# A change to a kernel

A Trainium2 kernel in raw Bass. Each change is traced through the code before it is run; then its result is given, and at the end why.

## The inputs

From the reference program:

~~~python
kernel_name = 'mk_seq_postln_d1_jaxref_r4_90f761'
_drawn_inputs = setup_inputs
def setup_inputs(seed: int=0):
    np.random.seed(seed)
    _w = jnp.asarray
    def _L0_attn_setup():
        import jax, jax.numpy as jnp
        import numpy as np
        NUM_HEADS = 16
        ATT_WINDOW = 128
        GLOBAL_SIZE = 64
        key = jax.random.key(seed)
        ks = jax.random.split(key, 10)
        B, S, HID = (1, 512, 256)
        w = lambda k: jax.random.normal(k, (HID, HID), jnp.float32) * 0.02
        b = lambda k: jax.random.normal(k, (HID,), jnp.float32) * 0.02
        return {'x': jax.random.normal(ks[0], (B, S, HID), jnp.float32), 'wq': w(ks[1]), 'bq': b(ks[2]), 'wk': w(ks[3]), 'bk': b(ks[4]), 'wv': w(ks[5]), 'bv': b(ks[6]), 'wo': w(ks[7]), 'bo': b(ks[8])}
    _L0_attn_in = _L0_attn_setup()
    def _L0_ffn_setup():
        import jax, jax.numpy as jnp
        import numpy as np
        B, T, D, E, H = (8, 512, 256, 8, 64)
        LN_EPS = 1e-05
        key = jax.random.key(seed)
        ks = jax.random.split(key, 4)
        return {'x': jax.random.normal(ks[0], (B, T, D), dtype=jnp.float32), 'Wg': jax.random.normal(ks[1], (E, D), dtype=jnp.float32) * 0.02, 'ln_scale': jnp.ones((E, D), dtype=jnp.float32), 'ln_bias': jnp.zeros((E, D), dtype=jnp.float32), 'W1': jax.random.normal(ks[2], (E, D, H), dtype=jnp.float32) * 0.02, 'b1': jnp.zeros((E, H), dtype=jnp.float32), 'W2': jax.random.normal(ks[3], (E, H, D), dtype=jnp.float32) * 0.02, 'b2': jnp.zeros((E, D), dtype=jnp.float32)}
    _L0_ffn_in = _L0_ffn_setup()
    _d = {'L0_attn_x': _L0_attn_in['x'], 'L0_attn_wq': _L0_attn_in['wq'], 'L0_attn_bq': _L0_attn_in['bq'], 'L0_attn_wk': _L0_attn_in['wk'], 'L0_attn_bk': _L0_attn_in['bk'], 'L0_attn_wv': _L0_attn_in['wv'], 'L0_attn_bv': _L0_attn_in['bv'], 'L0_attn_wo': _L0_attn_in['wo'], 'L0_attn_bo': _L0_attn_in['bo'], 'L0_ffn_Wg': _L0_ffn_in['Wg'], 'L0_ffn_ln_scale': _L0_ffn_in['ln_scale'], 'L0_ffn_ln_bias': _L0_ffn_in['ln_bias'], 'L0_ffn_W1': _L0_ffn_in['W1'], 'L0_ffn_b1': _L0_ffn_in['b1'], 'L0_ffn_W2': _L0_ffn_in['W2'], 'L0_ffn_b2': _L0_ffn_in['b2']}
    _x0 = _d['L0_attn_x']
    _d['L0_attn_x'] = jax.random.normal(jax.random.fold_in(jax.random.key(seed), 1), (2, 2048, 256), dtype=_x0.dtype)
    del _x0
    return _d
def setup_inputs(seed=0):
    import zlib
    import numpy as np
    out = dict(_drawn_inputs(seed))
    spreads = {'L0_ffn_ln_scale': (1.0, 0.6),
     'L0_ffn_ln_bias': (0.0, 2.0),
     'L0_ffn_b1': (0.0, 0.8),
     'L0_ffn_b2': (0.0, 0.1)}
    factors = {'L0_attn_wq': 8.0,
     'L0_attn_bq': 8.0,
     'L0_attn_wk': 8.0,
     'L0_attn_bk': 40.745,
     'L0_attn_wv': 8.0,
     'L0_attn_bv': 4.929,
     'L0_attn_wo': 5.678,
     'L0_attn_bo': 5.328}
    for name, (base, spread) in spreads.items():
        noise = np.random.default_rng([zlib.crc32(name.encode()), seed]).standard_normal(out[name].shape)
        drawn = base * np.exp(spread * noise) if base else spread * noise
        out[name] = jnp.asarray(drawn.astype(out[name].dtype))
    for name, factor in factors.items():
        out[name] = (out[name] * factor).astype(out[name].dtype)
    return out
~~~

## The kernel

This version passes the check below. Parts that the changes do not touch are left out, as marked.

~~~python
import concourse.bass as bass
from concourse import mybir
from contextlib import ExitStack
def windowed_attention_then_top1_experts(
    nc: bass.Bass,
    x_dram: bass.AP,
    wq_dram: bass.AP,
    bq_dram: bass.AP,
    wk_dram: bass.AP,
    bk_dram: bass.AP,
    wv_dram: bass.AP,
    bv_dram: bass.AP,
# ... lines 13 to 22 left out
):
# ... lines 24 to 30 left out
    P = 128
    B, S, HID = x_dram.shape
# ... lines 33 to 39 left out
    WPB = S // WINDOW
    KC = HID // P
# ... lines 42 to 49 left out
    CUT = -1.0e30
    EXPERTS, _, EH = w1_dram.shape
    FC = EXPERTS * EH // P
    EPC = P // EH
    EPS = 1e-5
    TG = 4
    NG = NW // TG
    NVEC = 3 * EXPERTS + 3
    GT = TG * P
    RSQRT_SEED = float(0x5F3759DF)
    NEWTON = 3
    NEWTON_STEPS = 2 + 3 * NEWTON
    FACTOR_STEPS = 5 + 2 * NEWTON_STEPS
    ctx = ExitStack()
    with ctx:
        def sb(name, shape, dt=fp32):
            return ctx.enter_context(nc.sbuf_tensor(name, shape, dt))
        def sem(name):
            return ctx.enter_context(nc.semaphore(name))
        with ExitStack() as first:
            def early_sb(name, shape, dt=fp32):
                return first.enter_context(nc.sbuf_tensor(name, shape, dt))
            w_raw = early_sb("w_raw", [P, 4, KC, HID])
            shifted = early_sb("shifted", [P, UNITS, HPU * P])
            probs = early_sb("probs", [P, UNITS, HPU * P])
            xg = early_sb("xg", [P, HID])
            xgT = early_sb("xgT", [P, KC, P])
# ... lines 77 to 82 stand in the diff
        x_part = [sb(f"x_part{i}", [P, KC, P], fp32r) for i in range(2)]
        wv_part = [sb(f"wv_part{i}", [P, KC, HID], fp32r) for i in range(2)]
        wo_part = [sb(f"wo_part{i}", [P, KC, HID], fp32r) for i in range(2)]
        rows = sb("rows", [P, NW * HID])
        wT = sb("wT", [P, 4, KC, HID])
        bv_wide = sb("bv_wide", [P, KC, P])
        out_bias = sb("out_bias", [P, HID])
        ident = sb("ident", [P, P])
        ident_b = sb("ident_b", [P, P], bf16)
        pid = sb("pid", [P, 1], i32)
        pbits = sb("pbits", [P, 4], i32)
# ... lines 94 to 104 left out
        xsumT = sb("xsumT", [P, B, KC, P])
        v_all = sb("v_all", [P, B * NV])
        with ExitStack() as attention_only:
            xs = attention_only.enter_context(nc.sbuf_tensor("xs", [P, 2, HID], fp32))
            xT = attention_only.enter_context(nc.sbuf_tensor("xT", [P, 2, KC, P], fp32))
            table = attention_only.enter_context(nc.sbuf_tensor("table", [P, NW * EXW], fp32))
            q_part = [attention_only.enter_context(nc.sbuf_tensor(f"q_part{i}", [P, 2, KC, 2, P], fp32r)) for i in range(2)]
            k_part = [attention_only.enter_context(nc.sbuf_tensor(f"k_part{i}", [P, 2, KC, QUADS, P], fp32r)) for i in range(2)]
        w2 = sb("w2", [P, FC, HID])
        hm_part = [sb(f"hm_part{i}", [P, 2, FC, GT], fp32r) for i in range(2)]
# ... lines 115 to 121 stand in the diff
        va = sb("va", [P, 2, HEADS * VP])
        pvT = sb("pvT_t", [P, 512])
        row_max = sb("row_max_t", [P, 2, HEADS])
        guard = sb("guard_t", [P, 2, HEADS])
        dg, pg, vg = shifted, probs, va[:, 1, :]
        e_arg = sb("e_arg_t", [P, 2, 2 * HEADS])
        e_val = sb("e_val_t", [P, 2, 2 * HEADS])
        rest = sb("rest_t", [P, 2, NV])
        gl = sb("gl_t", [P, NV])
        num = sb("num_t", [P, 2, NV])
        rden = sb("rden_t", [P, 2, HEADS])
# ... lines 133 to 142 left out
        nt = sb("newton_t", [P, NW])
        nx = sb("newton_x", [P, NW])
        vec_rows = sb("vec_rows", [NVEC, HID])
        vecT = sb("vecT", [P, KC, NVEC])
        bq_col, bk_col, bv_col = (vecT[:, :, 3 * EXPERTS + i] for i in range(3))
        b1_rows = sb("b1_rows", [FC, P])
        w1 = sb("w1", [P, KC, EXPERTS, EH])
        b1 = sb("b1", [P, FC])
        b1s = sb("b1s", [P, FC])
        b2_f = attn[0:3 * EXPERTS, 0, :]
# ... lines 153 to 160 stand in the diff
        w1s = xh[:].rearrange("p t n -> p (t n)").rearrange("p (c n) -> p c n", c=KC)
        xhT = xsum[:, 0, :].rearrange("p (b c n) -> p b c n", b=2, c=KC)
        gate = sb("gate", [P, KC, VP])
        zT = sb("zT", [P, P])
        zmax = sb("zmax", [P, 2, TG])
        hit = sb("hit", [P, TG, EXPERTS])
        onehot = sb("onehot", [P, TG, 3, EXPERTS], bf16)
        hT = xsum[:, 1, :].rearrange("p (f n) -> p f n", f=FC)
        ystat = sb("ystat", [P, 2, TG, 2])
        yrs = sb("yrs", [P, 2, TG])
# ... lines 171 to 173 left out
        ps = ctx.enter_context(nc.psum_tensor("ps", [P, 8, 512], fp32))
        ps_score = [ps[:, 0, :], ps[:, 1, :]]
        ps_dT = [ps[:, 2, :], ps[:, 3, :]]
        ps_xq = ps[:, 4, :]
        ps_kv = ps[:, 5, :]
        ps_rao = ps[:, 6, :]
        ps_pv = ps[:, 7, :]
        def batch_bank(b):
            return ps_dT[0] if b == 0 else ps_pv
        def group_banks(n):
            return (ps[:, 0, :], ps[:, 1, :], ps[:, 4, :]) if isinstance(n, int) and n == 0 else (ps[:, 6, :], ps[:, 6, :], ps[:, 7, :])
# ... lines 185 to 198 left out
        def need(eng, s, count):
            if not isinstance(count, int) or count > 0:
                eng.wait_ge(s, count)
# ... lines 202 to 205 left out
        pool_const = sem("pool_const")
# ... lines 207 to 293 left out
        ln_ready = sem("ln_ready")
        xh_ready = sem("xh_ready")
        xhT_in_psum = sem("xhT_in_psum")
        xhT_ready = sem("xhT_ready")
        high_ready = sem("high_ready")
        low_ready = sem("low_ready")
        zT_in_psum = sem("zT_in_psum")
        zT_ready = sem("zT_ready")
        z_in_psum = sem("z_in_psum")
        route_step = sem("route_step")
        onehot_ready = sem("onehot_ready")
# ... lines 305 to 313 stand in the diff
        w2_low_ready = sem("w2_low_ready")
        y_in_psum = sem("y_in_psum")
        ysum_ready = sem("ysum_ready")
        ybn_ready = sem("ybn_ready")
        ystat_ready = sem("ystat_ready")
        y_newton = sem("y_newton")
        yrs_ready = sem("yrs_ready")
        y_centred = sem("y_centred")
        yout_ready = sem("yout_ready")
        last_out_ready = sem("last_out_ready")
        stored = [sem("stored0"), sem("stored1")]
# ... lines 325 to 351 left out
        def _(sp):
# ... lines 353 to 355 left out
            def step(t, p, steady=False):
# ... lines 357 to 359 left out
                if not steady and t == NW - 1:
                    sp.wait_ge(v_in_psum, NW)
                    sp.wait_ge(x_low_ready, NW)
                    sp.dma_start(w2[:], w2_dram.rearrange("(c e) h d -> (e h) c d", e=EPC)).then_inc(ld_w2, 16)
# ... lines 364 to 369 left out
            for i in range(8):
                k = NW // 8
                sp.dma_start(rows_v[:, i * k:(i + 1) * k, :], x_w[:, i * k:(i + 1) * k, :]).then_inc(ld_x[i], 16)
                if i == 3:
                    sp.dma_start(out_bias[:], bo_dram.rearrange("(a n) -> a n", a=1).broadcast_to([P, HID])).then_inc(ld_bo, 16)
                    for k in range(3):
                        sp.dma_start(b2_f[EXPERTS * k:EXPERTS * (k + 1), :], b2_dram).then_inc(ld_b, 16)
# ... lines 377 to 397 left out
                        sp.wait_ge(last_out_ready, j + 1)
                        sp.dma_start(out_t[:, (n - 2) * TG:(n - 1) * TG, :][:, half, :], yout[:, p, half, :]).then_inc(stored[p], 16)
                elif live_group(n - 2, steady):
                    sp.wait_ge(yout_ready, n - 1)
                    sp.dma_start(out_t[:, bass.ds((n - 2) * TG, TG), :], yout[:, p, :, :]).then_inc(stored[p], 16)
            expert_steps(sp, step)
            sp.wait_ge(stored[0], 16 * (NG // 2))
            sp.wait_ge(stored[1], 16 * (NG // 2 + 1))
        @block.gpsimd
        def _(pool):
# ... lines 408 to 426 stand in the diff
                return pool.tensor_tensor(q_part[1][:, slot], qf[:], q_part[0][:, slot].bitcast(fp32), ALU.subtract)
            for part in k_part:
                pool.memset(part[:, 0].bitcast(fp32), 0.0).then_inc(k_zero[0], 1)
            def sum_windows(b):
                for i in range(4):
                    pool.wait_ge(ld_x[4 * b + i], 16)
                n = WPB // 2 * HID
                base = b * WPB * HID
                pool.tensor_tensor(xsum[:, b, 0:n], rows[:, base:base + n], rows[:, base + n:base + 2 * n],
                                   ALU.add).then_inc(pool_step, 1)
                k = 1
                while n > HID:
                    n //= 2
                    pool.wait_ge(pool_step, 4 * b + k)
                    done = pool.tensor_tensor(xsum[:, b, 0:n], xsum[:, b, 0:n], xsum[:, b, n:2 * n], ALU.add)
# ... lines 442 to 447 left out
            def take_low(n, p, pair):
                half = slice(pair * 2 * P, (pair + 1) * 2 * P)
                need(pool, h_in_psum, 4 * (n - 1))
                pool.wait_ge(high_ready, 2 * n + pair + 1)
                pool.tensor_tensor(xh_part[1][:, p, :, half], xhT[:, p, :, half], xh_part[0][:, p, :, half].bitcast(fp32),
                                   ALU.subtract).then_inc(low_ready, 1)
            def step(t, p, steady=False):
                nxt, cur, prev, pp = (live(t + k, steady) for k in (1, 0, -1, -2))
                def cut(u):
                    pool.wait_ge(shifted_ready, 4 * t + u + 1)
                    part = shifted[:, u, :].rearrange("p (h j) -> p h j", j=P)[:, :, 0:P:STRIDE]
                    pool.tensor_tensor(part, part, cut_cols[:], ALU.add).then_inc(cut_ready, 1)
# ... lines 460 to 463 left out
                if cur:
                    cut(0)
                if prev:
# ... lines 467 to 472 left out
                    pool.tensor_tensor(r, r, e[:, 0:HEADS].unsqueeze(2).broadcast_to([P, HEADS, VA]),
                                       ALU.mult).then_inc(rest_step, 1)
                    pool.tensor_tensor(wide(gl[:]), wide(table[:, bass.ds((t - 1) * EXW, NV)]),
                                       e[:, HEADS:2 * HEADS].unsqueeze(2).broadcast_to([P, HEADS, VA]),
                                       ALU.mult).then_inc(rest_step, 1)
                    pool.wait_ge(rest_step, 3 * t - 1)
                    pool.tensor_tensor(rest[:, 1 - p, :], rest[:, 1 - p, :], gl[:], ALU.add).then_inc(rest_step, 1)
                if cur:
# ... lines 481 to 485 left out
                if pp:
# ... lines 487 to 489 left out
                    pool.tensor_tensor(biased[:, p, :], row(rows, t - 2, HID), out_bias[:], ALU.add).then_inc(biased_ready, 1)
# ... lines 491 to 494 left out
                if cur:
# ... lines 496 to 500 left out
                if cur:
# ... lines 502 to 507 left out
                if prev:
                    need(pool, aT_in_psum, t - 2)
                    pool.wait_ge(rden_ready, t)
                    pool.tensor_tensor(attn[:, 1 - p, :].rearrange("p (h e) -> p h e", e=DH),
                                       wide(num[:, 1 - p, :])[:, :, 0:DH],
                                       rden[:, 1 - p, :].unsqueeze(2).broadcast_to([P, HEADS, DH]),
                                       ALU.mult).then_inc(attn_ready, 1)
# ... lines 515 to 523 left out
            def step(n, p, steady=False):
# ... lines 525 to 530 left out
                for c in range(2):
                    if live_group(n, steady):
                        pool.wait_ge(hm_high_ready, 4 * n + c + 1)
                        pool.tensor_tensor(hm_part[1][:, p, c, :], hT[:, c, :], hm_part[0][:, p, c, :].bitcast(fp32),
# ... lines 535 to 537 left out
                if pp:
                    pool.wait_ge(y_centred, n - 1)
                    pool.wait_ge(yrs_ready, n - 1)
                    pool.tensor_tensor(yout[:, p, :, :], yout[:, p, :, :],
                                       yrs[:, p, :].unsqueeze(2).broadcast_to([P, TG, HID]), ALU.mult).then_inc(yout_ready, 1)
            expert_steps(pool, step)
        @block.scalar
        def _(act):
            for i, src in enumerate((wg_dram, ln_scale_dram, ln_bias_dram)):
                act.dma_start(vec_rows[EXPERTS * i:EXPERTS * (i + 1), :], src).then_inc(ld_gate, 16)
            for i, src in enumerate((bq_dram, bk_dram, bv_dram)):
                act.dma_start(vec_rows[3 * EXPERTS + i:3 * EXPERTS + i + 1, :],
                              src.rearrange("(a n) -> a n", a=1)).then_inc(ld_gate, 16)
            act.dma_start(b1_rows[:], b1_dram.rearrange("(c e) h -> c (e h)", e=EPC)).then_inc(ld_gate, 16)
            act.wait_ge(pool_const, 1)
# ... lines 553 to 557 left out
            def key_rows(bank):
                for c in range(KC):
                    last = act.activation(kf[:, c, :], bank[:, c * P:(c + 1) * P], ACT.Identity, bias=bk_col[:, c:c + 1])
# ... lines 561 to 566 left out
            copy(xgT[:].rearrange("p c n -> p (c n)"), ps[:, 5, 0:HID]).then_inc(xgT_ready, 1)
            act.wait_ge(vecT_in_psum, 1)
            copy(b1[:], ps[:, 4, KC * NVEC:KC * NVEC + FC])
            copy(vecT[:].rearrange("p c n -> p (c n)"), ps[:, 4, 0:KC * NVEC]).then_inc(vecT_ready, 1)
            for i in (WV, WO):
                act.wait_ge(wT_in_psum, i + 1)
                copy(wT[:, i, :, :].rearrange("p c n -> p (c n)"), ps[:, i, :]).then_inc(wvo_ready, 1)
            for i, part in enumerate((wv_part, wo_part)):
                act.wait_ge(wvo_ready, i + 1)
                copy(part[0][:], wT[:, WV + i, :, :]).then_inc(wvo_high_ready, 1)
            act.wait_ge(kg_in_psum, 1)
            act.wait_ge(vecT_ready, 1)
            key_rows(ps[:, 7, :]).then_inc(kgf_ready, 1)
            act.wait_ge(kgf_ready, 1)
            act.wait_ge(k_zero[1], 1)
# ... lines 582 to 588 stand in the diff
                act.wait_ge(xsumT_in_psum, b + 1)
                copy(xsumT[:, b, :, :].rearrange("p c n -> p (c n)"), batch_bank(b)[:, 0:HID]).then_inc(xsumT_ready, 1)
            def scale_rows(n, pair):
                for j in (2 * pair, 2 * pair + 1):
                    w = TG * n + j
                    act.activation(xh[:, j, :], row(rows, w, HID), ACT.Copy, scale=rs2[:, bass.ds(w, 1)]).then_inc(xh_ready, 1)
            def evacuate(n, p, pair, more):
                need(act, zT_in_psum, n - 1)
                need(act, low_ready, 2 * (n - 1))
                act.wait_ge(xhT_in_psum, 2 * n + pair + 1)
                act.activation(xhT[:, p, :, pair * 2 * P:(pair + 1) * 2 * P].rearrange("p c (t n) -> p t c n", t=2),
                               group_banks(n)[pair].rearrange("p (t c n) -> p t c n", t=2, c=KC), ACT.Copy).then_inc(xhT_ready, 1)
                if more:
                    scale_rows(n + 1, pair)
            def keep_logits(n):
                need(act, z_in_psum, n)
                act.wait_ge(zT_in_psum, n + 1)
                copy(zT[:], group_banks(n)[2][:, 0:P]).then_inc(zT_ready, 1)
# ... lines 607 to 613 stand in the diff
                def exp(w, u):
                    g = 4 * w + u
                    need(act, pv_in_psum, g - 3)
                    act.wait_ge(dT_in_psum, g + 1)
                    act.activation(probs[:, u, :], ps_dT[u % 2], ACT.Exp).then_inc(probs_ready, 1)
                if not steady and t == NW:
                    evacuate(0, 0, 0, True)
                if prev:
                    exp(t - 1, 2)
                    need(act, rest_step, 3 * (t - 2))
                    act.wait_ge(e_arg_ready, t)
# ... lines 625 to 651 left out
                if cur:
# ... lines 653 to 665 left out
                if not steady and t == NW + 1:
                    act.activation(e_arg[:, 0, 0:HEADS], zeros16[:], ACT.Gelu)
# ... lines 668 to 676 left out
                if cur:
# ... lines 678 to 681 left out
            for u in range(UNITS):
                act.wait_ge(gT_in_psum, u + 1)
                act.activation(pg[:, u, :], ps[:, u, :], ACT.Exp).then_inc(g_probs, 1)
            act.wait_ge(g_pv, 1)
            copy(pvT[:], ps_pv).then_inc(g_pvT_ready, 1)
            keep_xsumT(0)
            act.wait_ge(g_sums_in_psum, 1)
            for c in range(KC):
                last = copy(g_row[:, c * NV // KC:(c + 1) * NV // KC].rearrange("p (u a e) -> p u a e", u=UNITS, a=2),
                            ps_pv.rearrange("p (c a q e) -> p c q a e", c=KC, a=2, q=QUADS)[:, c, :, :, 0:VA])
            last.then_inc(g_sums_ready, 1)
            attention_steps(act, step, first=0)
            def step(n, p, steady=False):
# ... lines 695 to 707 stand in the diff
                        keep_logits(n + 1)
                    if nxt and c == FC - 1:
                        keep_onehot(n + 1, 1 - p)
                    if cur:
                        hidden_high(c)
                if not steady and n == 1:
                    for k in kept:
                        act.wait_ge(k, 16 * (NW // 2))
                    act.wait_ge(ln_ready, 2)
            act.wait_ge(ffn_w_ready, 1)
            expert_steps(act, step)
        @block.vector
        def _(dve):
            count = [0]
            def link(ins):
# ... lines 723 to 729 stand in the diff
            link(dve.tensor_scalar(pbits[:, 3:4], pid[:], STRIDE - 1, None, ALU.bitwise_and))
            link(dve.tensor_scalar(cbits[:], cid[:], 2, None, ALU.logical_shift_right))
            dve.tensor_copy(pvals[:], pbits[:])
            link(dve.tensor_copy(cvals[:], cbits[:]))
            dve.tensor_scalar(q_scale[:, 0, :], pvals[:, 0:1].broadcast_to([P, P]), 0.0, SCALE, ALU.is_equal, ALU.mult)
            link(dve.tensor_scalar(q_scale[:, 1, :], pvals[:, 0:1].broadcast_to([P, P]), float(DH), SCALE, ALU.is_equal, ALU.mult))
            for i in (WQ, WK):
                dve.wait_ge(wT_in_psum, i + 1)
                dve.tensor_copy(wT[:, i, :, :].rearrange("p c n -> p (c n)"), ps[:, i, :]).then_inc(wqk_ready, 1)
            for part in k_part:
                last = dve.memset(part[:, 1].bitcast(fp32), 0.0)
            last.then_inc(k_zero[1], 1)
            for b in range(B):
                mine, other = (slice(k * GLOBALS, (k + 1) * GLOBALS) for k in (b, 1 - b))
                dve.memset(dg[mine, :, :].rearrange("p u (h j) -> p (u h) j", j=P)[:, :, other], CUT)
            dve.tensor_scalar(g_factor[:], cvals[:], pvals[:, 1:2], 1.0, ALU.is_equal, ALU.add)
            dve.tensor_scalar(is_glob[:], pvals[:, 3:4], 0.0, None, ALU.is_equal)
            link(dve.memset(zero_w[:], 1.0))
            link(dve.scalar_tensor_tensor(zero_w[:, 0:P:STRIDE], zero_w[:, 0:P:STRIDE], is_glob[:],
                                          zero_w[:, 0:P:STRIDE], ALU.subtract, ALU.mult))
            dve.tensor_scalar(neg_zero_w[:], zero_w[:], -1.0, None, ALU.mult)
            dve.tensor_scalar(cut_cols[:].rearrange("p h g -> p (h g)"), is_glob[:].broadcast_to([P, HPU * GPW]), CUT, None, ALU.mult)
            for b in range(B):
                dve.tensor_scalar(wide(v_all[:, b * NV:(b + 1) * NV])[:, :, DH], is_glob[:].broadcast_to([P, HEADS]),
                                  float(-GLOBALS), float(S), ALU.mult, ALU.add)
# ... lines 755 to 759 left out
            dve.tensor_copy(gate[:, :, 0:EXPERTS], vecT[:, :, 0:EXPERTS])
            dve.tensor_copy(bv_wide[:], bv_col.unsqueeze(2).broadcast_to([P, KC, P])).then_inc(consts_ready, 1)
            dve.wait_ge(consts_ready, 1)
            def queries(c, bank):
                return dve.scalar_tensor_tensor(qf[:, c, :, :], bank[:, c * P:(c + 1) * P].unsqueeze(1).broadcast_to([P, 2, P]),
                                                bq_col[:, c:c + 1], q_scale[:], ALU.add, ALU.mult)
# ... lines 766 to 769 left out
            for c in range(KC):
                last = queries(c, ps[:, 6, :])
# ... lines 772 to 780 left out
            def scale(u):
                dve.wait_ge(gs_in_psum, u + 1)
                for b in range(B):
                    factor = g_factor[b * GLOBALS:(b + 1) * GLOBALS, b * GLOBALS:(b + 1) * GLOBALS]
                    last = dve.tensor_tensor(in_batch(b, dg[:, u, :]), in_batch(b, ps[:, u, :]),
                                             factor.unsqueeze(1).broadcast_to([GLOBALS, HPU, GLOBALS]), ALU.mult)
# ... lines 787 to 800 left out
            def newton_of(k, x, y, t):
                if k == 0:
                    return dve.tensor_scalar(t.bitcast(i32), x.bitcast(i32), 1, None, ALU.logical_shift_right)
                if k == 1:
                    return dve.tensor_scalar(y.bitcast(i32), t.bitcast(i32), -1.0, RSQRT_SEED, ALU.mult, ALU.add)
                if k % 3 == 2:
                    return dve.scalar_tensor_tensor(t, y, -0.5, y, ALU.mult, ALU.mult)
                if k % 3 == 0:
                    return dve.tensor_tensor(t, t, x, ALU.mult)
                return dve.scalar_tensor_tensor(y, t, 1.5, y, ALU.add, ALU.mult)
            def factors(first, end, k0, k1):
# ... lines 812 to 814 left out
                for k in range(k0, k1):
                    if k == 0:
                        dve.wait_ge(moments_ready, end)
                        last = dve.tensor_scalar(nx[:, part], var, EPS, None, ALU.add)
# ... lines 819 to 822 left out
                    if k == n + 1:
                        last = dve.tensor_tensor(var1[:, part], r, r, ALU.mult)
                    if k == n + 2:
                        last = dve.tensor_tensor(var1[:, part], var1[:, part], var, ALU.mult)
                    if k == n + 3:
                        last = dve.tensor_scalar(var1[:, part], var1[:, part], EPS, None, ALU.add)
                    if n + 4 <= k < FACTOR_STEPS - 1:
                        last = newton_of(k - n - 4, var1[:, part], rs2[:, part], nt[:, part])
                    if k == FACTOR_STEPS - 1:
                        last = dve.tensor_tensor(rs2[:, part], r, rs2[:, part], ALU.mult)
# ... lines 833 to 837 left out
            def take_high(n, p, pair):
                half = slice(pair * 2 * P, (pair + 1) * 2 * P)
                need(dve, h_in_psum, 4 * (n - 1))
                need(dve, low_ready, 2 * (n - 1))
                dve.wait_ge(xhT_ready, 2 * n + pair + 1)
                dve.tensor_copy(xh_part[0][:, p, :, half], xhT[:, p, :, half]).then_inc(high_ready, 1)
            ROUTE_STEPS = 5
            EARLY_SLOTS = 7
            def route(k, n):
                z = group_banks(n)[2][:, P:2 * P].rearrange("p (t e) -> p t e", e=VP)[:, :, 0:EXPERTS]
# ... lines 848 to 850 left out
                if k == 1:
                    dve.tensor_tensor(hit[:], z, zmax[:, 0, :].unsqueeze(2).broadcast_to([P, TG, EXPERTS]),
                                      ALU.is_equal).then_inc(route_step, 1)
                if k == 2:
                    dve.tensor_tensor(hit[:], hit[:], rank[:].unsqueeze(1).broadcast_to([P, TG, EXPERTS]),
                                      ALU.mult).then_inc(route_step, 1)
                if k == 3:
                    dve.tensor_reduce(zmax[:, 1, :], hit[:], op=ALU.max, axis=AX.X).then_inc(route_step, 1)
                if k == 4:
                    dve.tensor_tensor(onehot[:], hit[:].unsqueeze(2).broadcast_to([P, TG, 3, EXPERTS]),
                                      zmax[:, 1, :].unsqueeze(2).unsqueeze(2).broadcast_to([P, TG, 3, EXPERTS]),
# ... lines 862 to 877 left out
            def step(t, p, steady=False):
                nxt, cur, prev, pp = (live(t + k, steady) for k in (1, 0, -1, -2))
# ... lines 880 to 895 left out
                def numerator():
# ... lines 897 to 900 left out
                    for c in range(KC):
                        half = slice(c * NV // KC, (c + 1) * NV // KC)
                        view = num[:, 1 - p, half].rearrange("p (u a e) -> p u a e", u=UNITS, a=2)
                        last = dve.tensor_tensor(view, sums[:, c, :, :, 0:VA],
                                                 rest[:, 1 - p, half].rearrange("p (u a e) -> p u a e", u=UNITS, a=2), ALU.add)
# ... lines 906 to 910 left out
                def early(slot):
                    k = EARLY_SLOTS * (t - LOOP_A[1]) + slot if not steady else -1
                    if cur and 0 <= k < FACTOR_STEPS:
                        factors(0, EARLY, k, k + 1)
                if cur:
# ... lines 916 to 919 left out
                    dve.tensor_tensor(rest[:, p, :], ps_rao[:, 0:NV], v_all[:, bass.ds(t // WPB * NV, NV)],
                                      ALU.add).then_inc(rest_ready, 1)
# ... lines 922 to 944 left out
                if cur:
# ... lines 946 to 948 left out
                if cur:
# ... lines 950 to 954 left out
                if cur:
# ... lines 956 to 959 left out
                if cur:
# ... lines 961 to 967 left out
                if not steady and t == NW + 1:
                    dve.wait_ge(pv_in_psum, 4 * NW)
                    dve.wait_ge(high_ready, 2)
                    for pair in range(2):
                        half = slice(pair * 2 * P, (pair + 1) * 2 * P)
                        dve.tensor_tensor(xh_part[1][:, 0, :, half], xhT[:, 0, :, half], xh_part[0][:, 0, :, half].bitcast(fp32),
                                          ALU.subtract).then_inc(low_ready, 1)
                    dve.wait_ge(b1_in_psum, 1)
                    for k in range(EPC):
                        part = slice(k * EH, (k + 1) * EH)
                        last = dve.tensor_tensor(b1s[part, :], ps[part, 0, k:EPC * FC:EPC], b1[part, :], ALU.add)
                    last.then_inc(ffn_w_ready, 1)
                if pp:
# ... lines 981 to 983 left out
                    dve.tensor_tensor(residual[:, p, :], ps_rao[:, 0:HID], biased[:, p, :], ALU.add).then_inc(residual_ready, 1)
# ... lines 985 to 989 left out
                if cur:
# ... lines 991 to 994 left out
                if cur:
# ... lines 996 to 998 left out
                if cur:
# ... lines 1000 to 1011 left out
            for c in range(KC):
                last = dve.tensor_tensor(w1s[:, c, :].rearrange("p (e h) -> p e h", h=EH), w1[:, c, :, :],
                                         vecT[:, c, EXPERTS:2 * EXPERTS].unsqueeze(2).broadcast_to([P, EXPERTS, EH]), ALU.mult)
            link(last)
            high, low = w1_part
            link(dve.tensor_copy(high[:], w1s))
            dve.tensor_tensor(low[:], w1s, high[:].bitcast(fp32), ALU.subtract)
            dve.wait_ge(ld_b, 48)
            dve.tensor_scalar(b2_sel[:, 0:1], pvals[:, 1:2], 1.5, None, ALU.is_le)
            dve.tensor_scalar(b2_sel[:, 2:3], pvals[:, 1:2], 3.5, None, ALU.is_ge)
            link(dve.tensor_copy(b2_h[:, 0, :], b2_f))
            link(dve.tensor_tensor(b2_t[0], b2_f, b2_h[:, 0, :], ALU.subtract))
            link(dve.tensor_copy(b2_h[:, 1, :], b2_t[0]))
            link(dve.tensor_tensor(b2_t[1], b2_t[0], b2_h[:, 1, :], ALU.subtract))
            link(dve.tensor_tensor(b2_sel[:, 1:2], b2_sel[:, 0:1], b2_sel[:, 2:3], ALU.add))
            link(dve.tensor_scalar(b2_sel[:, 1:2], b2_sel[:, 1:2], -1.0, 1.0, ALU.mult, ALU.add))
# ... lines 1028 to 1034 stand in the diff
            dve.tensor_tensor(out_bias[:], ps_pv[:, 0:HID], out_bias[:], ALU.add).then_inc(out_bias_ready, 1)
            dve.wait_ge(vall_ready, 1)
            dve.wait_ge(guards_in_table, 16)
            attention_steps(dve, step, first=0)
            last = (NW - 1) % 2
            dve.wait_ge(residual_ready, NW)
            dve.bn_stats(bn6[:, 0, :], residual[:, last, :]).then_inc(bn_ready, 1)
            dve.wait_ge(bn_ready, NW)
            dve.bn_aggr(mean_var[:, last, :], bn6[:, 0, :]).then_inc(stats_ready, 1)
            dve.wait_ge(stats_ready, NW)
            dve.tensor_copy(row(stats, NW - 1, 2), mean_var[:, last, :]).then_inc(moments_ready, 1)
            for k in kept:
                dve.wait_ge(k, 16 * (EARLY // 2))
            def step(n, p, steady=False):
                nxt, cur, prev, pp = (live_group(n + k, steady) for k in (1, 0, -1, -2))
                y = yrs[:, p, :]
                def newton(k):
                    at = NEWTON_STEPS * (n - 2)
                    if k == 0:
                        dve.wait_ge(ystat_ready, n - 1)
                        last = dve.tensor_scalar(yvar[:], ystat[:, p, :, 1], EPS, None, ALU.add)
# ... lines 1056 to 1066 left out
                def finish(j):
# ... lines 1068 to 1071 left out
                    dve.scalar_tensor_tensor(ysum[:, 1 - p, j, :], row(rows, w, HID), rs1[:, bass.ds(w, 1)],
                                             ps[:, 4 + j % 2, 0:HID], ALU.mult, ALU.add).then_inc(ysum_ready, 1)
                    newtons(3 * j, 3 * j + 2)
                    dve.wait_ge(ysum_ready, w + 1)
                    dve.bn_stats(bn6[:, j, :], ysum[:, 1 - p, j, :]).then_inc(ybn_ready, 1)
                def hidden_low(m, pm, c):
                    dve.wait_ge(hm_high_ready, 4 * m + c + 1)
                    dve.tensor_tensor(hm_part[1][:, pm, c, :], hT[:, c, :], hm_part[0][:, pm, c, :].bitcast(fp32),
                                      ALU.subtract).then_inc(hm_low_ready[1], 1)
                for c in range(FC):
                    if prev and c == 0:
# ... lines 1083 to 1092 stand in the diff
                        for k in range(ROUTE_STEPS):
                            route(k, n + 1)
                    if prev:
                        finish(c)
                    elif pp:
                        newtons(3 * c, 3 * c + 2)
                    if prev and c == FC - 1:
                        dve.wait_ge(ybn_ready, 4 * n)
                    newtons(3 * c + 2, 3 * c + 3)
                    if not steady and n == 0:
                        factors(EARLY, NW, c * 7, min(c * 7 + 7, FACTOR_STEPS))
# ... lines 1104 to 1106 left out
                if not steady and n == NG + 1:
                    need(dve, stored[p], 16 * ((n - 2) // 2))
                    dve.wait_ge(yrs_ready, n - 1)
                    for j in range(TG):
                        last = dve.tensor_scalar(yout[:, p, j, :], ysum[:, p, j, :], ystat[:, p, j, 0:1], yrs[:, p, j:j + 1],
                                                 ALU.subtract, ALU.mult)
                        if j % 2:
                            last.then_inc(last_out_ready, 1)
                if prev:
                    for j in range(TG):
                        last = dve.bn_aggr(ystat[:, 1 - p, j, :], bn6[:, j, :])
                    last.then_inc(ystat_ready, 1)
            expert_steps(dve, step)
        @block.tensor
        def _(pe):
            mm = nc.tensor.matmul
            def product(out, lhsT, rhs):
# ... lines 1124 to 1130 stand in the diff
            last.then_inc(xgT_in_psum, 1)
            for i in range(4):
                pe.wait_ge(ld_w[i], 16)
                for oc in range(KC):
                    for ic in range(KC):
                        last = nc.tensor.transpose(ps[:, i, ic * HID + oc * P:ic * HID + (oc + 1) * P],
                                                   w_raw[:, i, oc, ic * P:(ic + 1) * P], ident[:])
                last.then_inc(wT_in_psum, 1)
            pe.wait_ge(ld_gate, 112)
            for c in range(KC):
                last = nc.tensor.transpose(ps[:, 4, c * NVEC:(c + 1) * NVEC],
                                           vec_rows[:, c * P:(c + 1) * P], ident[0:NVEC, 0:NVEC])
            last = nc.tensor.transpose(ps[:, 4, KC * NVEC:KC * NVEC + FC], b1_rows[:], ident[0:FC, 0:FC])
# ... lines 1144 to 1146 left out
            for o in range(KC):
                last = product(ps[:, 7, o * P:(o + 1) * P], lambda c: wT[:, WK, c, o * P:(o + 1) * P], lambda c: xgT[:, c, :])
            last.then_inc(kg_in_psum, 1)
            for o in range(KC):
                last = product(ps[:, 6, o * P:(o + 1) * P], lambda c: wT[:, WQ, c, o * P:(o + 1) * P], lambda c: xgT[:, c, :])
            last.then_inc(qg_in_psum, 1)
            pe.wait_ge(wvo_ready, 2)
            product(ps[:, 4, HID:2 * HID], lambda c: xgT[:, c, :], lambda c: wT[:, WV, c, :]).then_inc(vg_in_psum, 1)
            SPLIT = ((0, 0), (1, 0), (0, 1))
            def split_product(out, rows_part, w_part):
                terms = [(a, b, c) for a, b in SPLIT for c in range(KC)]
                for i, (a, b, c) in enumerate(terms):
                    last = mm(out, rows_part[a][:, c, :], w_part[b][:, c, :], start=(i == 0), stop=(i == len(terms) - 1))
                return last
            def score(bank, slot, u):
                for i, (a, b) in enumerate(SPLIT):
                    last = mm(bank, q_part[a][:, slot, u // 2, u % 2, :], k_part[b][:, slot, u // 2, :, :].rearrange("p q j -> p (q j)"),
                              start=(i == 0), stop=(i == 2))
                return last
            def sum_rows(b):
                pe.wait_ge(pool_step, 4 * (b + 1))
                for c in range(KC):
                    last = mm(batch_bank(b)[:, c * P:(c + 1) * P], xsum[:, b, c * P:(c + 1) * P], zero_w[:], start=True, stop=True)
# ... lines 1170 to 1173 left out
            def window_sums(t, p):
                need(pe, residual_ready, t - 1)
                pe.wait_ge(v_ready, t + 2)
                mm(ps_rao[:, 0:NV], neg_zero_w[:], padded(va[:, 1 - p, :])[:, :, 0:VA], start=True, stop=True).then_inc(r_in_psum, 1)
            def turn_rows(n, pair):
# ... lines 1179 to 1182 left out
                for j in range(2):
                    for k in range(KC):
                        last = nc.tensor.transpose(group_banks(n)[pair][:, (j * KC + k) * P:(j * KC + k + 1) * P],
                                                   xh[:, 2 * pair + j, k * P:(k + 1) * P], ident[:])
                last.then_inc(xhT_in_psum, 1)
            def logits(n, p):
                pe.wait_ge(xhT_ready, 2 * n + 2)
                need(pe, ohT_ready, n)
                for k in range(KC):
                    for j in range(TG):
                        last = mm(group_banks(n)[2][quad(j), 0:P], gate[:, k, :], xhT[:, p, k, j * P:(j + 1) * P],
                                  start=(k == 0), stop=(k == KC - 1), tile_position=(0, 32 * j))
                last.then_inc(zT_in_psum, 1)
            def turn_logits(n):
                pe.wait_ge(zT_ready, n + 1)
                nc.tensor.transpose(group_banks(n)[2][:, P:2 * P], zT[:], ident[:]).then_inc(z_in_psum, 1)
            def turn_onehot(n):
                pe.wait_ge(onehot_ready, n + 1)
                for j in range(TG):
                    last = nc.tensor.transpose(group_banks(n)[2][0:3 * EXPERTS, 2 * P + j * P // 2:2 * P + (j + 1) * P // 2].bitcast(bf16),
                                               onehot[:, j, :, :].rearrange("p r e -> p (r e)"), ident_b[:])
                last.then_inc(ohT_in_psum, 1)
            def step(t, p, steady=False):
                nxt, cur, prev, pp = (live(t + k, steady) for k in (1, 0, -1, -2))
# ... lines 1207 to 1220 left out
                def weigh(w, u, pw):
# ... lines 1222 to 1224 left out
                    for i, h in enumerate(heads_of(u)):
                        last = mm(ps_pv[quad(i), u * P:(u + 1) * P], va[:, pw, h * VP:(h + 1) * VP],
                                  probs[:, u, i * P:(i + 1) * P], start=True, stop=True, tile_position=(0, 32 * i))
                    last.then_inc(pv_in_psum, 1)
                if cur:
# ... lines 1230 to 1244 left out
                if cur:
# ... lines 1246 to 1251 left out
                if not steady and t == NW + 1:
                    pe.wait_ge(ld_w1, 16 * KC)
                    for f in range(FC):
                        last = product(ps[:, 0, f * EPC:(f + 1) * EPC],
                                       lambda c: w1[:, c, f * EPC:(f + 1) * EPC, :].rearrange("p e h -> p (e h)"),
                                       lambda c: vecT[:, c, 2 * EXPERTS + f * EPC:2 * EXPERTS + (f + 1) * EPC])
                    last.then_inc(b1_in_psum, 1)
                if pp:
                    if cur:
# ... lines 1261 to 1277 left out
                if cur:
# ... lines 1279 to 1283 left out
                if cur:
# ... lines 1285 to 1297 left out
                if cur:
# ... lines 1299 to 1314 left out
            for u in range(UNITS):
                score(ps[:, u, :], 1, u).then_inc(gs_in_psum, 1)
# ... lines 1317 to 1319 left out
            for u in range(UNITS):
                pe.wait_ge(gs_shifted, u + 1)
                for i in range(HPU):
                    last = nc.tensor.transpose(ps[:, u, i * P:(i + 1) * P], dg[:, u, i * P:(i + 1) * P], ident[:])
                last.then_inc(gT_in_psum, 1)
            for u in range(UNITS):
                pe.wait_ge(g_probs, u + 1)
                for i, h in enumerate(heads_of(u)):
                    last = mm(ps_pv[quad(i), u * P:(u + 1) * P], vg[:, h * VP:(h + 1) * VP], pg[:, u, i * P:(i + 1) * P],
# ... lines 1329 to 1336 left out
            sum_values(0)
            pe.wait_ge(consts_ready, 1)
            pe.wait_ge(g_sums_ready, 1)
            product(ps_pv[:, 0:HID], lambda c: bv_wide[:, c, :], lambda c: wT[:, WO, c, :]).then_inc(bias_in_psum, 1)
            attention_steps(pe, step, first=0)
            def step(n, p, steady=False):
                nxt, cur, prev = (live_group(n + k, steady) for k in (1, 0, -1))
                for c in range(FC):
                    if cur:
                        if c == 0:
                            if not steady and n == 0:
# ... lines 1348 to 1363 stand in the diff
                        turn_onehot(n + 1)
                    if nxt and c == 2:
                        logits(n + 1, 1 - p)
                        if not prev:
                            turn_logits(n + 1)
                    if prev:
                        w = TG * (n - 1) + c
                        if not steady and n == 1 and c == 0:
                            pe.wait_ge(w2_low_ready, 1)
                        need(pe, ysum_ready, w - 1)
                        y = ps[:, 4 + c % 2, 0:HID]
                        for f in range(FC):
                            if c == 0:
                                pe.wait_ge(hm_low_ready[f // 2], 2 * (n - 1) + f % 2 + 1)
                            for i, (a, b) in enumerate(SPLIT):
                                mm(y, hm_part[a][:, 1 - p, f, c * P:(c + 1) * P], w2_part[b][:, f, :],
                                   start=(f == 0 and i == 0), stop=False)
                        mm(y, ohT[:, 1 - p, c * P:(c + 1) * P], b2_stack[:], start=False, stop=True).then_inc(y_in_psum, 1)
# ... lines 1382 to 1406 left out
~~~

## The check

Each version is built for the chip and then run in the instruction-level simulator with its race detector on. The run must end, and the outputs must be finite and agree with the reference within bounds. A version can fail by a data race, a semaphore race, a deadlock, NaN or inf, wrong values, a read of memory that it has not written, or a refusal by the build. The simulator fills memory that was never written with NaN and refuses most reads of bytes that still belong to an earlier tile.

## Change 1, to the kernel above

~~~diff
--- before.py
+++ after.py
@@ -77,6 +77,7 @@
             cid = early_sb("cid", [P, P], i32)
             cbits = early_sb("cbits", [P, P], i32)
             cvals = early_sb("cvals", [P, P])
+        ohT = sb("ohT", [P, 2, GT], bf16)
         w1_part = [sb(f"w1_part{i}", [P, KC, EXPERTS * EH], fp32r) for i in range(2)]
         xh_part = [sb(f"xh_part{i}", [P, 2, KC, GT], fp32r) for i in range(2)]
         a_part = [sb(f"a_part{i}", [P, KC, P], fp32r) for i in range(2)]
@@ -115,7 +116,6 @@
         ysum = sb("ysum", [P, 2, TG, HID])
         yout = sb("yout", [P, 2, TG, HID])
         w2_part = [sb(f"w2_part{i}", [P, FC, HID], fp32r) for i in range(2)]
-        ohT = sb("ohT", [3 * EXPERTS, 2, GT], bf16)
         sb("rest_of_k_part", [P, 2 * HID])
         qf = sb("qf", [P, KC, 2, P])
         kf = sb("kf", [P, KC, P])
@@ -153,8 +153,8 @@
         b2_h = sb("b2_h", [3 * EXPERTS, 2, HID], bf16)
         b2_sel = sb("b2_sel", [P, 3])
         b2_t = [residual[0:3 * EXPERTS, 0, :], residual[0:3 * EXPERTS, 1, :], biased[0:3 * EXPERTS, 0, :]]
-        b2_stack = sb("b2_stack", [3 * EXPERTS, HID], bf16)
-        pick = sb("pick", [3 * EXPERTS, FC, P], bf16)
+        b2_stack = sb("b2_stack", [P, HID], bf16)
+        others_off = sb("others_off", [P, FC, P], bf16)
         rank = sb("rank", [P, EXPERTS])
         rank_i = sb("rank_i", [P, EXPERTS], i32)
         xh = sb("xh", [P, TG, HID])
@@ -305,9 +305,7 @@
         ohT_in_psum = sem("ohT_in_psum")
         ohT_ready = sem("ohT_ready")
         h_in_psum = sem("h_in_psum")
-        mask_in_psum = sem("mask_in_psum")
         h_ready = sem("h_ready")
-        hm_ready = sem("hm_ready")
         hm_high_ready = sem("hm_high_ready")
         hm_low_ready = [sem("hm_low_ready0"), sem("hm_low_ready1")]
         w2_high_ready = sem("w2_high_ready")
@@ -408,19 +406,23 @@
             pool.memset(zeros16[:], 0.0).then_inc(pool_const, 1)
             pool.memset(ident[:], 0.0).then_inc(pool_const, 1)
             pool.memset(ident_b[:], 0.0).then_inc(pool_const, 1)
-            pool.memset(pick[:], 0.0).then_inc(pool_const, 1)
-            pool.wait_ge(pool_const, 4)
+            pool.memset(others_off[:], 0.0).then_inc(pool_const, 1)
+            pool.memset(ohT[:], 0.0).then_inc(pool_const, 1)
+            pool.memset(b2_stack[:], 0.0).then_inc(pool_const, 1)
+            pool.wait_ge(pool_const, 6)
+            pool.memset(others_off[0:EXPERTS], CUT).then_inc(pool_const, 1)
             for m in (ident, ident_b):
                 pool.affine_select(out=m[:], in_=m[:], compare_op=ALU.not_equal, fill=1.0, base=0,
                                    pattern=[[-1, P]], channel_multiplier=1).then_inc(pool_const, 1)
             pool.iota(pid[:], pattern=[[0, 1]], base=0, channel_multiplier=1).then_inc(pool_const, 1)
             pool.iota(cid[:], pattern=[[1, P]], base=0, channel_multiplier=0).then_inc(pool_const, 1)
-            pool.affine_select(out=pick[:].rearrange("r c (k h) -> r c k h", k=EPC), in_=pick[:].rearrange("r c (k h) -> r c k h", k=EPC),
-                               compare_op=ALU.not_equal, fill=1.0, base=0,
+            off = others_off[0:EXPERTS].rearrange("r c (k h) -> r c k h", k=EPC)
+            pool.wait_ge(pool_const, 11)
+            pool.affine_select(out=off, in_=off, compare_op=ALU.not_equal, fill=0.0, base=0,
                                pattern=[[-EPC, FC], [-1, EPC], [0, EH]], channel_multiplier=1).then_inc(pool_const, 1)
             pool.iota(rank_i[:], pattern=[[-1, EXPERTS]], base=EXPERTS, channel_multiplier=0).then_inc(pool_const, 1)
             pool.memset(va[:], 0.0).then_inc(pool_const, 1)
-            pool.wait_ge(pool_const, 11)
+            pool.wait_ge(pool_const, 14)
             pool.memset(padded(va[:].rearrange("p b n -> p (b n)"))[:, :, DH:VA], 1.0).then_inc(pool_const, 1)
             pool.memset(table[:], 0.0).then_inc(table_zero, 1)
             def query_low(slot):
@@ -582,7 +584,7 @@
             key_high(1).then_inc(kg_high_ready, 1)
             act.wait_ge(qgf_ready, 1)
             query_high(1).then_inc(qg_high_ready, 1)
-            act.wait_ge(pool_const, 12)
+            act.wait_ge(pool_const, 15)
             act.wait_ge(vg_in_psum, 1)
             copy(padded(vg)[:, :, 0:DH], ps[:, 4, HID:2 * HID].rearrange("p (h e) -> p h e", e=DH)).then_inc(vg_ready, 1)
             def keep_xsumT(b):
@@ -607,7 +609,7 @@
             def keep_onehot(n, p):
                 need(act, y_in_psum, 4 * (n - 1))
                 act.wait_ge(ohT_in_psum, n + 1)
-                act.activation(ohT[:, p, :], group_banks(n)[2][0:3 * EXPERTS, 2 * P:2 * P + GT // 2].bitcast(bf16),
+                act.activation(ohT[0:3 * EXPERTS, p, :], group_banks(n)[2][0:3 * EXPERTS, 2 * P:2 * P + GT // 2].bitcast(bf16),
                                ACT.Copy).then_inc(ohT_ready, 1)
             def step(t, p, steady=False):
                 nxt, cur, prev, pp = (live(t + k, steady) for k in (1, 0, -1, -2))
@@ -695,13 +697,13 @@
                 nxt, cur, prev = (live_group(n + k, steady) for k in (1, 0, -1))
                 def hidden_high(c):
                     need(act, y_in_psum, 4 * (n - 1))
-                    act.wait_ge(hm_ready, 4 * n + c + 1)
+                    act.wait_ge(h_ready, 4 * n + c + 1)
                     copy(hm_part[0][:, p, c, :], hT[:, c, :]).then_inc(hm_high_ready, 1)
                 for c in range(FC):
                     if cur:
                         need(act, hm_low_ready[c // 2], 2 * (n - 1) + c % 2 + 1)
                         act.wait_ge(h_in_psum, 4 * n + c + 1)
-                        act.activation(hT[:, c, :], ps[:, c % 2, :], ACT.Gelu, bias=b1s[:, c:c + 1]).then_inc(h_ready, 1)
+                        act.activation(hT[:, c, :], ps[:, c, :], ACT.Gelu, bias=b1s[:, c:c + 1]).then_inc(h_ready, 1)
                     if nxt and c < 2:
                         evacuate(n + 1, 1 - p, c, live_group(n + 2, steady))
                     if nxt and c == 2:
@@ -723,7 +725,7 @@
                 count[0] += 1
                 ins.then_inc(dve_const, 1)
                 dve.wait_ge(dve_const, count[0])
-            dve.wait_ge(pool_const, 10)
+            dve.wait_ge(pool_const, 13)
             dve.tensor_scalar(pbits[:, 0:1], pid[:], DH, None, ALU.bitwise_and)
             dve.tensor_scalar(pbits[:, 1:2], pid[:], 2, None, ALU.logical_shift_right)
             dve.tensor_scalar(pbits[:, 2:3], pid[:], 6, None, ALU.logical_shift_right)
@@ -1028,7 +1030,7 @@
             rs = slice(0, 3 * EXPERTS)
             link(dve.tensor_scalar(b2_t[2], b2_t[1], b2_sel[rs, 2:3], None, ALU.mult))
             link(dve.scalar_tensor_tensor(b2_t[0], b2_h[:, 1, :], b2_sel[rs, 1:2], b2_t[2], ALU.mult, ALU.add))
-            dve.scalar_tensor_tensor(b2_stack[:], b2_h[:, 0, :], b2_sel[rs, 0:1], b2_t[0], ALU.mult, ALU.add)
+            dve.scalar_tensor_tensor(b2_stack[rs], b2_h[:, 0, :], b2_sel[rs, 0:1], b2_t[0], ALU.mult, ALU.add)
             keep_values(0)
             dve.wait_ge(bias_in_psum, 1)
             dve.wait_ge(ld_bo, 16)
@@ -1083,10 +1085,6 @@
                         hidden_low(n - 1, 1 - p, FC - 1)
                     if cur and c == FC - 1:
                         hidden_low(n, p, FC - 2)
-                    if cur:
-                        dve.wait_ge(h_ready, 4 * n + c + 1)
-                        dve.wait_ge(mask_in_psum, 4 * n + c + 1)
-                        dve.tensor_tensor(hT[:, c, :], ps[:, 2 + c % 2, :], hT[:, c, :], ALU.mult).then_inc(hm_ready, 1)
                     if nxt and c < 2:
                         take_high(n + 1, 1 - p, c)
                     if nxt and c == 2:
@@ -1124,7 +1122,7 @@
                 for c in range(KC):
                     last = mm(out, lhsT(c), rhs(c), start=(c == 0), stop=(c == KC - 1))
                 return last
-            pe.wait_ge(pool_const, 6)
+            pe.wait_ge(pool_const, 9)
             pe.wait_ge(ld_xg, 16)
             for c in range(KC):
                 last = nc.tensor.transpose(ps[:, 5, c * P:(c + 1) * P], xg[:, c * P:(c + 1) * P], ident[:])
@@ -1348,16 +1346,14 @@
                                 pe.wait_ge(ffn_w_ready, 1)
                             pe.wait_ge(high_ready, 2 * n + 2)
                             pe.wait_ge(low_ready, 2 * n + 2)
-                        need(pe, h_ready, 4 * n + c - 1)
+                        need(pe, h_ready, 4 * n + c - 3)
                         terms = [(k, a, b) for k in range(KC) for a, b in SPLIT]
                         for i, (k, a, b) in enumerate(terms):
-                            last = mm(ps[:, c % 2, :], w1_part[a][:, k, c * P:(c + 1) * P],
-                                      xh_part[b][:, p, k, :], start=(i == 0), stop=(i == len(terms) - 1))
-                        last.then_inc(h_in_psum, 1)
+                            mm(ps[:, c, :], w1_part[a][:, k, c * P:(c + 1) * P],
+                               xh_part[b][:, p, k, :], start=(i == 0), stop=False)
                         if c == 0:
                             pe.wait_ge(ohT_ready, n + 1)
-                        need(pe, hm_ready, 4 * n + c - 1)
-                        mm(ps[:, 2 + c % 2, :], pick[:, c, :], ohT[:, p, :], start=True, stop=True).then_inc(mask_in_psum, 1)
+                        mm(ps[:, c, :], others_off[:, c, :], ohT[:, p, :], start=False, stop=True).then_inc(h_in_psum, 1)
                     if nxt and c < 2:
                         turn_rows(n + 1, c)
                     if nxt and c == 3:
~~~

### Trace

1. Hunks in order.
- `ohT` moves from after `w2_part` to just after the `first` block. Its shape goes from [3 * EXPERTS, 2, GT] to [P, 2, GT], bf16.
- `b2_stack` grows to P partitions. `pick` becomes `others_off`, [P, FC, P] bf16.
- Semaphores `mask_in_psum` and `hm_ready` go.
- Pool setup has new memsets (`others_off`, `ohT`, `b2_stack`, the CUT rows), a new affine_select with fill 0.0, and waits of 6, 11 and 14.
- ACT waits for pool_const 15. `keep_onehot` writes rows 0:24 of `ohT`. `hidden_high` waits on `h_ready`. Gelu reads `ps[:, c, :]`.
- DVE waits for 13, writes `b2_stack[rs]`, and loses the mask multiply.
- PE waits for 9. The hidden sums use banks 0 to 3, and the mask matmul joins the same accumulation group.

2. pool_const by hand.
- zeros16 1, ident 2, ident_b 3, others_off 4, ohT 5, b2_stack 6; wait 6.
- CUT rows 7, ident and ident_b selects 8 and 9, pid 10, cid 11; wait 11.
- The off select 12, rank_i 13, va 14; wait 14; va ones 15.
- PE needs both identities, which is 9. DVE needs pid, cid and rank_i, which is 13. ACT needs the va ones, which is 15.
All three counts match. The CUT memset precedes the select that reads it, with `pool.wait_ge(pool_const, 11)` between them.

3. Is the mask arithmetic right? In `others_off[r, c, k*64+h]`, the select tests r - 2c - k. It is zero exactly for expert r = 2c + k, and there 0.0 replaces CUT. A token routed to e adds 0 to the columns of e and -1e30 to all other columns, and Gelu of that tends to 0. Rows 8 to 23 of `others_off` are zero, so the three repeats in the onehot do not add twice. Rows 24 to 127 are zero in `ohT`, `others_off` and `b2_stack`, provided the memsets survive. The values are sound.

4. PSUM banks. For group n, chunk c, PE waits for `4 * n + c - 3`.
- At n=0 nothing is needed for c up to 3.
- At n=1, c=0 it waits for 1, the Gelu of (0,0), which was the last reader of bank 0.
- At n=7, c=3 it waits for 28, the Gelu of (6,3).
This is the right count for one bank per chunk. `h_in_psum` now sits on the closing matmul, so Gelu sees the mask. For n=0, banks 0 and 1 held `xhT` turns; `high_ready` follows `xhT_ready`, and the b1 read in bank 0 is covered by `ffn_w_ready`. No collision shows here.

5. `hT` after the DVE multiply is removed. ACT writes chunk c, then waits for its own `h_ready` at 4n+c+1 and copies the high part. Pool or DVE subtracts after `hm_high_ready`. The next Gelu into that chunk needs `hm_low_ready` at 2(n-1)+c%2+1. The chain is complete without `hm_ready`.

6. Where does `ohT` now lie? The `first` stack closes before it is allocated, so its space is handed out again. Sizes per partition under `first`: w_raw 4·2·256·4 = 8192, shifted 4·512·4 = 8192, probs 8192, xg 1024, xgT 1024, then cid, cbits and cvals 512 each.

Before the change, what followed was w1_part 2·4096 = 8192, xh_part 2·8192 = 16384, and a_part 2048. That puts w1_part exactly on w_raw, xh_part exactly on shifted plus probs, and a_part on xg plus xgT. The layout is a deliberate overlay.

Now `ohT`, 2·512·2 = 2048 bytes, takes offset 0, which is w_raw[:, 0], the raw query weight. Everything after it slides by 2048.

7. Is the new write into those bytes ordered? Pool issues `pool.memset(ohT[:], 0.0)` as its fifth instruction, with no wait before it. The load of w_raw completes on `ld_w[i]`, on which PE waits before `nc.tensor.transpose(ps[:, i, ...], w_raw[:, i, oc, ...])`. The line that issues that load is left out. PE waits only for pool_const 9 and `ld_w[0]`. The memset is therefore ordered before the PE read, but nothing on Pool orders it against the DMA's write. Unless the unseen DMA issue waits on pool_const, the two writes race. If the memset lands last, wq is zeroed; if the DMA lands last, `ohT` rows 24 to 127 hold float bits read as bf16, multiplied by zero rows of `others_off`.

8. The slide of w1_part. w1_part[1] now spans 6144 to 10240, and shifted begins at 8192. So its last 2048 bytes lie on shifted unit 0. DVE writes `low[:]` before `attention_steps(dve, step, first=0)`, and the attention steps then keep rewriting shifted unit 0 (Pool's `cut(0)` works there). The low part of w1 for its second k chunk is destroyed with values near CUT, and the expert matmuls read it. This needs no unseen wait to go wrong.

9. The other end of the move. The attention_only buffers were xs 2048, xT 2048, table 128·EXW, q_part 8192 and k_part 16384 (with QUADS of 4). Over them lie w2 4096, hm_part 32768, ysum and yout 16384, w2_part 8192, ohT 2048 and rest_of_k_part 2048, which is 65536 in all. EXW stands in left-out lines; at 288 the lower sum is also 65536, and the filler's name says it covers the rest of k_part. Without `ohT` the upper sum is 63488, so `qf` (2048 bytes) would fall on the last 2048 bytes of k_part[1], slot 1, c=1. DVE rewrites `qf` through attention by `queries`, while PE reads k_part[1] in `score`. The waits written for the two buffers do not treat them as one memory, so this is a second likely race.

10. Is the build in danger? The total is unchanged but for the larger partition counts, and the Bass allocator reserves bytes on all 128 partitions anyway. bf16 matmuls inside an fp32r accumulation group already occur with `ohT` and `b2_stack`. No refusal shows.

11. Weighing. The counts, masks and banks hold. The placement of `ohT` does not: its startup memset falls on w_raw while the weight load is in flight, w1_part[1] falls on live shifted, and qf probably on k_part. The first is met at the very start, as two unordered writes, and a race detector should report it before any value is compared. Wrong values or NaN would follow otherwise. The forecast is a data race.

Verdict before the run: it fails with a data race (chance of passing: 5 in 100).

### Result

The version failed with a data race.

~~~text
RaceCondition: Single-core race (core 0)
WRITE(w_raw) without proper synchronization with prior op WRITE(ohT) which is Pool instruction #9, but this WRITE is only synchronized with Pool instructions through #4. The current op is SDMA packets on HWDGE queue of SP (qSPDynamicHW) engines 0,1,2,3,4,5,6,7,8,9,10,11,12,13,14,15 (#1 on engine 0).
Prior Instruction I-205 :  PL Memset out=[dt.bfloat16@ohT_set:[[1024, 128], [1, 1024]]] mode=Const constant=0  update:S[pool_const]++1
Current Instruction I-53 :  SP DMACopy out=[dt.float32@w_raw_set:[[2048, 128], [256, 2], [1, 256]]] in=[dt.float32@in_L0_attn_wq_dram_set:[[256, 128], [32768, 2], [1, 256]]] queue=qSPDynamicHW mode=Copy oob_is_err=True cce_op=AluOpType.bypass single_packet=False ant_dge_precooked=True  update:S[ld_proj0]+=16
  Fi
~~~

## Trying a fix

Step 7 found it: Pool instruction #9 is the `ohT` memset, and I-53 is SP's unordered load into `w_raw`. `ohT` needs bytes of its own, and the overlays of steps 8 and 9 need their old offsets. The message is cut after "Fi".

~~~diff
--- before.py
+++ after.py
@@ -78,5 +78,4 @@
             cbits = early_sb("cbits", [P, P], i32)
             cvals = early_sb("cvals", [P, P])
-        ohT = sb("ohT", [P, 2, GT], bf16)
         w1_part = [sb(f"w1_part{i}", [P, KC, EXPERTS * EH], fp32r) for i in range(2)]
         xh_part = [sb(f"xh_part{i}", [P, 2, KC, GT], fp32r) for i in range(2)]
@@ -117,5 +116,6 @@
         yout = sb("yout", [P, 2, TG, HID])
         w2_part = [sb(f"w2_part{i}", [P, FC, HID], fp32r) for i in range(2)]
-        sb("rest_of_k_part", [P, 2 * HID])
+        sb("rest_of_k_part", [P, 4 * HID])
+        ohT = sb("ohT", [P, 2, GT], bf16)
         qf = sb("qf", [P, KC, 2, P])
         kf = sb("kf", [P, KC, P])
~~~

Without `ohT` in front, `w1_part` and `xh_part` return to their old overlays. The filler of 4 * HID floats covers the end of `k_part`, and `ohT` follows it on bytes that, with the likely EXW of 288, no earlier tensor owned. Its zeros then survive until `keep_onehot`. The cost is 2048 more bytes per partition; the left-out declarations hide the total, so running out of SBUF is the main risk. The counts and banks held in steps 2 and 4. Chance of passing: 77 in 100.

The patched version passed the check.

The run confirms that the extra 2048 bytes per partition fit in SBUF and that the check no longer finds a race; the patched version was not run on a chip. The patch cures the fault and keeps the mask inside the accumulation group. It gives up the sharing of bytes between `ohT` and `k_part` that the kernel had before change 1. That `ohT` shared them then, and lies clear of `k_part` now, rests on `EXW` = 288, a guess at left-out lines. Neither hunk was tested alone.

## Why change 1 failed

Two writes to the same bytes need an order; the message reports that these two have none. Before the change, `ohT` lay after `w2_part` and had no startup memset, so no such write could meet the weight load.

A chip would meet this fault too: the Trainium skill's page "Trainium Architecture — The Big Picture" calls unsynchronized concurrent access to the same memory a real hazard. If the memset lands last, `wq` is zeroed. If the load lands last, the zero padding of `ohT` is lost. Neither order was run.

The trace in hindsight. The trace's forecast was right. Steps 6 and 7 decided it: byte sizes put `ohT` on `w_raw[:, 0]`, and Pool had no wait before the memset. Step 7 left one doubt, the unseen load; the message settles it. Step 7 also says that PE waits "only" for `pool_const` 9 and `ld_w[0]`; PE waits for `ld_xg` as well, which does not order the memset against the load of `w_raw`.

Step 8 says "destroyed with values near CUT". `cut` adds `cut_cols` only at `0:P:STRIDE`, and that is CUT only where `is_glob` holds, so `cut` brings only a part of the overwritten words near `CUT`. The overlap itself recounts: `w1_part[1]` spans 6144 to 10240 and `shifted` starts at 8192. The instruction that fills `shifted` in the attention steps before `cut` is left out, and this fault was not run.

Step 6 says "Everything after it slides by 2048". That holds only as far as `w2_part`: `rest_of_k_part`, `qf` and what follows keep their addresses, because `ohT` no longer lies between `w2_part` and them. This is why `k_part` slides toward `qf` in step 9.

Step 9 took up `EXW` as 288, a value from left-out lines. Both sums of 65536 recount, so the overlap of `qf` on `k_part[1]` is likely; it was not run. The patched version has neither of the faults of steps 8 and 9: `w1_part` starts on `w_raw` again, and with that value the filler of 4096 bytes ends where `k_part` ends.

To carry over. When a buffer moves in a kernel whose later tensors reuse a closed stack's bytes, add up the offsets on both sides of the move. A new memset of it must be ordered against every access, by a DMA or by an engine, to the bytes it now shares, and must come after the earlier buffer's last use of them if both buffers' values are to be kept.
